# A change to a kernel

A Trainium2 kernel in Tile for eight cores. Each change is traced through the code before it is run; then its result is given, and at the end why.

## The inputs

From the reference program:

~~~python
kernel_name = 'mk_seq_preln_d1_jaxref_r8_d16aee'
_drawn_inputs = setup_float32
def setup_float32(seed: int=0):
    np.random.seed(seed)
    _w = jnp.asarray
    def _L0_attn_setup():
        import jax, jax.numpy as jnp
        import numpy as np
        LN_EPS = 1e-05
        def _phi(x):
            return jax.nn.elu(x) + 1.0
        key = jax.random.key(0)
        ks = jax.random.split(key, 5)
        B, N, D = (4, 1024, 128)
        s = 1.0 / np.sqrt(D)
        return {'H': jax.random.normal(ks[0], (B, N, D), dtype=jnp.float32), 'W_qkv': jax.random.normal(ks[1], (3 * D, D), dtype=jnp.float32) * s, 'b_qkv': jax.random.normal(ks[2], (3 * D,), dtype=jnp.float32) * 0.01, 'W_proj': jax.random.normal(ks[3], (D, D), dtype=jnp.float32) * s, 'b_proj': jax.random.normal(ks[4], (D,), dtype=jnp.float32) * 0.01, 'gamma': jnp.ones((D,), dtype=jnp.float32), 'beta': jnp.zeros((D,), dtype=jnp.float32)}
    _L0_attn_in = _L0_attn_setup()
    def _L0_ffn_setup():
        import jax, jax.numpy as jnp
        import numpy as np
        D_MODEL = 128
        HIDDEN = 512
        N_EXPERTS = 8
        TOP_K = 2
        key = jax.random.key(0)
        k_x, k_r, k_w1, k_w2 = jax.random.split(key, 4)
        x = jax.random.normal(k_x, (2, 128, D_MODEL), dtype=jnp.float32)
        Wr = jax.random.normal(k_r, (D_MODEL, N_EXPERTS), dtype=jnp.float32) * 0.02
        W1 = jax.random.normal(k_w1, (N_EXPERTS, D_MODEL, HIDDEN), dtype=jnp.float32) * 0.02
        W2 = jax.random.normal(k_w2, (N_EXPERTS, HIDDEN, D_MODEL), dtype=jnp.float32) * 0.02
        return {'x': x, 'Wr': Wr, 'W1': W1, 'W2': W2}
    _L0_ffn_in = _L0_ffn_setup()
    _d = {'L0_attn_H': _L0_attn_in['H'], 'L0_attn_W_qkv': _L0_attn_in['W_qkv'], 'L0_attn_b_qkv': _L0_attn_in['b_qkv'], 'L0_attn_W_proj': _L0_attn_in['W_proj'], 'L0_attn_b_proj': _L0_attn_in['b_proj'], 'L0_attn_gamma': _L0_attn_in['gamma'], 'L0_attn_beta': _L0_attn_in['beta'], 'L0_ffn_Wr': _L0_ffn_in['Wr'], 'L0_ffn_W1': _L0_ffn_in['W1'], 'L0_ffn_W2': _L0_ffn_in['W2']}
    _x0 = _d['L0_attn_H']
    _d['L0_attn_H'] = jax.random.normal(jax.random.fold_in(jax.random.key(0), 1), (16, 256, 128), dtype=_x0.dtype)
    del _x0
    return _d
def setup_float32(seed=0):
    import zlib
    import numpy as np
    out = dict(_drawn_inputs(seed))
    spreads = {'L0_attn_gamma': (1.0, 0.2), 'L0_attn_beta': (0.0, 0.1)}
    factors = {'L0_ffn_Wr': 4.756, 'L0_ffn_W1': 4.547, 'L0_ffn_W2': 4.492}
    for name, (base, spread) in spreads.items():
        noise = np.random.default_rng([zlib.crc32(name.encode()), seed]).standard_normal(out[name].shape)
        drawn = base * np.exp(spread * noise) if base else spread * noise
        out[name] = jnp.asarray(drawn.astype(out[name].dtype))
    for name, factor in factors.items():
        out[name] = (out[name] * factor).astype(out[name].dtype)
    return out
def setup_inputs():
    return {k: jnp.asarray(v).astype(jnp.bfloat16) for k, v in setup_float32(0).items()}
~~~

## The kernel

This version passes the check below.

~~~python
import numpy as np
import ml_dtypes
import concourse.tile as tile
import concourse.bass as bass
from concourse import mybir
from concourse.libnrt import PhysicalAddress, get_dma_mask_from_physical, logical_to_physical_core_id
BF = mybir.dt.bfloat16
F32 = mybir.dt.float32
F16 = mybir.dt.float16
I32 = mybir.dt.int32
ALU = mybir.AluOpType
ACT = mybir.ActivationFunctionType
AX = mybir.AxisListType
ET = mybir.EngineType
GROUP = [list(range(8))]
NS = 960
BIG = 12582912.0
def input_shard_spec():
    return {"L0_attn_H": (("core_a", "core_b", "hbm"), None, None)}
def _consts():
    p = np.arange(128)
    ident = np.eye(128)
    cen = ident - 1.0 / 128
    ltri = p[:, None] < p[None, :]
    h_row = p // 8
    h_col = (p // 8 % 4) * 4 + p // 32
    m = h_row[:, None] == h_col[None]
    e = np.arange(8)
    ehx = np.tile(np.concatenate([np.tile(e / 2.0, 4), -0.25 * np.ones(8)])[None], (128, 1))
    cb = np.concatenate([ident, cen, m, ltri, ehx], 1).astype(ml_dtypes.bfloat16)
    sel = np.zeros((128, 36))
    sel[p, p % 64 // 2] = 1
    sel[p, 32 + p // 64 * 2 + p % 2] = 1
    sel = sel.astype(ml_dtypes.bfloat16)
    mha = (p // 8 % 4)[:, None] == np.arange(4)[None]
    slot = p[:, None] + 128 * np.arange(8)[None]
    slot[64:, 7] -= 64
    k = np.arange(7)
    row = np.concatenate([
        64 + 64 * e,
        [0], np.full(8, -BIG - 1),
        (k[:, None] + 6 - e[None]).ravel(),
    ])
    cf = np.concatenate([mha, slot, np.tile(row[None], (128, 1))], 1).astype(np.float32)
    return cb, sel, cf
def kernel(tc, ins, outs):
    nc = tc.nc
    H, Wqkv, bqkv = ins["L0_attn_H"], ins["L0_attn_W_qkv"], ins["L0_attn_b_qkv"]
    Wp, bp = ins["L0_attn_W_proj"], ins["L0_attn_b_proj"]
    gamma, beta = ins["L0_attn_gamma"], ins["L0_attn_beta"]
    Wr, W1, W2 = ins["L0_ffn_Wr"], ins["L0_ffn_W1"], ins["L0_ffn_W2"]
    out = outs[0]
    V, S, G, PE = nc.vector, nc.scalar, nc.gpsimd, nc.tensor
    cb_np, sel_np, cf_np = _consts()
    cbd = nc.inline_tensor(cb_np, name="cbd")
    seld = nc.inline_tensor(sel_np, name="seld")
    cfd = nc.inline_tensor(cf_np, name="cfd")
    with (
        tc.sbuf_pool(name="sb", bufs=1) as sb,
        tc.manual_schedule(engines={ET.PE, ET.SP, ET.Activation, ET.DVE, ET.Pool}),
    ):
        def T(shape, dt, name):
            return sb.tile(shape, dt, name=name)
        S.preload_act_table_set("natural_log_exp_and_others")
        h_sb = T([128, 4, 128], BF, "h_sb")
        for b in range(2):
            nc.sync.dma_start(out=h_sb[b * 64:(b + 1) * 64], in_=H[b].rearrange("(t r) d -> r t d", t=4))
        cb = T([128, 552], BF, "cb")
        nc.sync.dma_start(out=cb[:], in_=cbd[:, :])
        wq_sb = T([128, 3, 128], BF, "wq_sb")
        nc.sync.dma_start(out=wq_sb[:], in_=Wqkv[:, :].rearrange("(s p) c -> p s c", p=128))
        wp_sb = T([128, 128], BF, "wp_sb")
        nc.sync.dma_start(out=wp_sb[:], in_=Wp[:, :])
        wr_sb = T([128, 8], BF, "wr_sb")
        nc.sync.dma_start(out=wr_sb[:], in_=Wr[:, :])
        ga_c = T([128, 1], BF, "ga_c")
        nc.sync.dma_start(out=ga_c[:], in_=gamma[:, None])
        cf = T([128, 85], F32, "cf")
        nc.sync.dma_start(out=cf[:], in_=cfd[:, :])
        be_b = T([128, 128], BF, "be_b")
        nc.sync.dma_start(out=be_b[:], in_=beta[None, :].to_broadcast([128, 128]))
        bp_c = T([128, 1], BF, "bp_c")
        nc.sync.dma_start(out=bp_c[:], in_=bp[:, None])
        be_c = T([128, 1], BF, "be_c")
        nc.sync.dma_start(out=be_c[:], in_=beta[:, None])
        ga_b = T([128, 128], BF, "ga_b")
        nc.sync.dma_start(out=ga_b[:], in_=gamma[None, :].to_broadcast([128, 128]))
        wall = T([128, 2, 8, 512], BF, "wall")
        wo = T([128, 7, 2, 512], BF, "wo")
        sel = T([128, 36], BF, "sel")
        for e, f in ((0, 3), (3, 6), (6, 8)):
            nc.sync.dma_start(out=wall[:, 0, e:f], in_=W1[e:f].rearrange("e p c -> p e c"))
        nc.sync.dma_start(out=sel[:], in_=seld[:, :])
        for e, f in ((0, 4), (4, 8)):
            nc.sync.dma_start(out=wall[:, 1, e:f].rearrange("p e (c d) -> p (e c) d", c=4), in_=W2[e:f].rearrange("e (c p) d -> p (e c) d", p=128))
        bqz = T([128, 384], BF, "bqz")
        V.memset(bqz[:], 0.0)
        zw = T([128, 512], BF, "zw")
        V.memset(zw[:], 0.0)
        V.memset(bqz[0:2, 0:256], 1.0)
        onesq = T([128, 128], BF, "onesq")
        V.memset(onesq[:], 1.0)
        ones16 = T([128, 128], F16, "ones16")
        V.memset(ones16[:], 1.0)
        vx = T([128, 4, 132], BF, "vx")
        V.memset(vx[:, :, 128:132], 1.0)
        lg = T([128, 4, 9], F32, "lg")
        V.memset(lg[:], -3e38)
        rst = T([128, 4, 9], F32, "rst")
        V.memset(rst[:], 0.0)
        V.memset(rst[:, :, 0:1], -3e38)
        eps = T([128, 1], F32, "eps")
        V.memset(eps[:], 1e-5)
        mone = T([128, 1], F32, "mone")
        V.memset(mone[:], -1.0)
        mo = T([128, 9], F32, "mo")
        V.memset(mo[:], 7.0)
        xg = T([128, 1024], BF, "xg")
        ysl = T([128, 8, 128], BF, "ysl")
        every = [T([128, 8, 256], BF, f"every{a}") for a in range(2)]
        G.dma_start(out=bqz[0:1, 256:384].rearrange("o (hb ha v) -> o hb ha v", hb=4, ha=4),
                    in_=bqkv[256:384].rearrange("(ha hb v) -> hb ha v", hb=4, ha=4)[None])
        G.dma_start(out=bqz[0:1, 0:256], in_=bqkv[None, 0:256])
        ioi = T([128, NS], I32, "ioi")
        G.iota(ioi[:], pattern=[[1, NS]], base=0, channel_multiplier=0)
        iof = T([128, NS], F16, "iof")
        G.tensor_copy(iof[:], ioi[:])
        ident, cen, mask, ltri, ehx = cb[:, 0:128], cb[:, 128:256], cb[:, 256:384], cb[:, 384:512], cb[:, 512:552]
        mha, slot = cf[:, 0:4], cf[:, 4:12]
        thr8, soff, k56 = cf[:, 12:20], cf[:, 20:29], cf[:, 29:85].rearrange("p (k e) -> p k e", k=7)
        pid = nc.partition_id(engines=[ET.SP, ET.Activation, ET.Pool])
        with tc.psum_pool(name="ps", bufs=1) as ps:
            def warm(n, tag, cols=256):
                wm = ps.tile([128, 512], F32, name=f"wm{nc.next_id()}", tag=tag)
                for _ in range(n):
                    PE.matmul(wm[:, 0:cols], lhsT=zw[:, 0:128], rhs=zw[:, 0:cols], start=True, stop=True)
            warm(13, "b1")
            HT_ps = ps.tile([128, 512], BF, name="HT_ps", tag="b2")
            for t in range(4):
                PE.transpose(HT_ps[:, t * 128:(t + 1) * 128], h_sb[:, t], ident)
            k_ps = [ps.tile([128, 2, 128], F32, name=f"k_ps{i}", tag=f"b{6 + i}") for i in range(2)]
            for i in range(2):
                PE.matmul(k_ps[i][:], lhsT=onesq[:], rhs=bqz[:, 128:256].unsqueeze(1).to_broadcast([128, 2, 128]), start=True, stop=False)
            wT_ps = ps.tile([128, 384], BF, name="wT_ps", tag="b1")
            for s in range(3):
                PE.transpose(wT_ps[:, s * 128:(s + 1) * 128], wq_sb[:, s], ident)
            wpz = T([128, 4, 128], BF, "wpz")
            wpv = wp_sb[:].rearrange("e (it ig i2 v) -> e it i2 ig v", it=2, ig=4, i2=2)
            def expand(eng, k):
                o, i = wpz[:, k].rearrange("p (a b c) -> p a b c", a=4, b=4), wpv[:, k // 2, k % 2].unsqueeze(2).to_broadcast([128, 4, 4, 8])
                eng.tensor_copy(o, i)
            st1 = T([128, 4, 6], F32, "st1")
            mv1 = T([128, 4, 2], F32, "mv1")
            r1 = T([128, 4], F32, "r1")
            xn = T([128, 4, 128], BF, "xn")
            for i in range(2):
                sl = slice(2 * i, 2 * i + 2)
                for t in (2 * i, 2 * i + 1):
                    V.bn_stats(st1[:, t], h_sb[:, t])
                for t in (2 * i, 2 * i + 1):
                    V.bn_aggr(mv1[:, t], st1[:, t])
                S.activation(r1[:, sl], mv1[:, sl, 1], ACT.Ln, bias=1e-5)
                S.activation(r1[:, sl], r1[:, sl], ACT.Exp, scale=-0.5)
            for k in range(4):
                expand(G, k)
            HT = T([128, 512], BF, "HT")
            for t in range(4):
                V.tensor_scalar(xn[:, t], h_sb[:, t], mv1[:, t, 0:1], r1[:, t:t + 1], op0=ALU.subtract, op1=ALU.mult)
            wT = T([128, 384], BF, "wT")
            S.copy(wT[:, 0:256], wT_ps[:, 0:256])
            S.copy(
                wT[:, 256:384].rearrange("p (hb ha v) -> p ha hb v", hb=4, ha=4),
                wT_ps[:, 256:384].rearrange("p (ha hb v) -> p ha hb v", hb=4, ha=4),
            )
            wc_ps = ps.tile([128, 8], F32, name="wc_ps", tag="b4")
            PE.matmul(wc_ps[:], lhsT=cen, rhs=wr_sb[:], start=True, stop=True)
            wrc = T([128, 8], F32, "wrc")
            S.copy(wrc[:], wc_ps[:])
            wz1_ps = ps.tile([128, 4, 128], F32, name="wz1_ps", tag="b0")
            wzb = T([128, 4, 128], BF, "wzb")
            gaf = T([128, 1], F32, "gaf")
            G.tensor_copy(gaf[:], ga_c[:])
            gm9 = T([128, 9], F32, "gm9")
            G.tensor_scalar(gm9[:, 8:9], gaf[:], 1.0 / 128, None, op0=ALU.mult)
            G.tensor_scalar(gm9[:, 0:8], wrc[:], gaf[:], None, op0=ALU.mult)
            gmb = T([128, 9], BF, "gmb")
            G.tensor_copy(gmb[:], gm9[:])
            gml = T([128, 9], BF, "gml")
            G.tensor_tensor(gml[:], gm9[:], gmb[:], op=ALU.subtract)
            wrh = T([128, 8], BF, "wrh")
            G.tensor_copy(wrh[:], wrc[:])
            wrl = T([128, 8], BF, "wrl")
            G.tensor_tensor(wrl[:], wrc[:], wrh[:], op=ALU.subtract)
            q1 = T([128, 4], F32, "q1")
            G.tensor_scalar(q1[:], r1[:], 1.0, None, op0=ALU.add)
            xT_ps = [ps.tile([128, 256], BF, name=f"xT_ps{i}", tag=f"b{5 - i}") for i in range(2)]
            xT = T([128, 512], BF, "xT")
            for t in range(2):
                PE.transpose(xT_ps[0][:, t * 128:(t + 1) * 128], xn[:, t], ident)
            for k in range(4):
                PE.matmul(wz1_ps[:, k], lhsT=wpz[:, k], rhs=cen, start=True, stop=True)
            for t in range(2):
                PE.transpose(xT_ps[1][:, t * 128:(t + 1) * 128], xn[:, 2 + t], ident)
            S.copy(xT[:, 0:256], xT_ps[0][:])
            V.tensor_copy(xT[:, 256:512], xT_ps[1][:])
            S.copy(wzb[:], wz1_ps[:])
            ek = T([128, 4, 128], BF, "ek")
            kk = T([128, 4, 128], BF, "kk")
            for t in range(4):
                PE.matmul(k_ps[t // 2][:, t % 2], lhsT=xT[:, t * 128:(t + 1) * 128], rhs=wT[:, 128:256], start=False, stop=t % 2 == 1)
            xv = xT[:].rearrange("p (t b r i) -> p b i t r", t=4, b=2, r=4)
            q_ps = [ps.tile([128, 256], F32, name=f"q_ps{b}", tag=f"b{1 - b}") for b in range(2)]
            for b in range(2):
                PE.matmul(q_ps[b][:], lhsT=bqz[:, 0:128], rhs=onesq[:].unsqueeze(1).to_broadcast([128, 2, 128]), start=True, stop=False)
                PE.matmul(q_ps[b][:], lhsT=wT[:, 0:128], rhs=xv[:, b], start=False, stop=True)
            R_ps = ps.tile([128, 9], F32, name="R_ps", tag="b4")
            PE.matmul(R_ps[:], lhsT=cen, rhs=gmb[:], start=True, stop=False)
            PE.matmul(R_ps[:], lhsT=cen, rhs=gml[:], start=False, stop=True)
            Rf = T([128, 9], F32, "Rf")
            Rb = T([128, 9], BF, "Rb")
            Rl = T([128, 9], BF, "Rl")
            v_ps = ps.tile([128, 4, 128], F32, name="v_ps", tag="b3")
            PE.matmul(v_ps[:], lhsT=onesq[:], rhs=bqz[:, 256:384].unsqueeze(1).to_broadcast([128, 4, 128]), start=True, stop=False)
            for t in range(4):
                PE.matmul(v_ps[:, t], lhsT=xT[:, t * 128:(t + 1) * 128], rhs=wT[:, 256:384], start=False, stop=t == 3)
            bsum = T([128, 1], F32, "bsum")
            V.tensor_reduce(bsum[:], be_b[:], axis=AX.X, op=ALU.add)
            wz1 = T([128, 4, 4, 128], BF, "wz1")
            wz3 = T([128, 4, 2, 4, 9], BF, "wz3")
            def masked(dst, src, ha):
                V.tensor_scalar(dst[:, ha], src, mha[:, ha:ha + 1], None, op0=ALU.mult)
            masked(wz1, wzb[:], 2)
            eqq = T([128, 512], BF, "eqq")
            qT = T([128, 512], BF, "qT")
            for i in range(2):
                sl = slice(2 * i, 2 * i + 2)
                S.activation(ek[:, sl], k_ps[i][:], ACT.Exp, bias=-1.0)
                V.scalar_tensor_tensor(kk[:, sl], k_ps[i][:], 1.0, ek[:, sl], op0=ALU.max, op1=ALU.min)
            for b in range(2):
                sl = slice(b * 256, b * 256 + 256)
                S.activation(eqq[:, sl], q_ps[b][:], ACT.Exp, bias=-1.0)
            S.copy(vx[:, :, 0:128], v_ps[:])
            S.copy(Rf[:], R_ps[:])
            S.copy(Rb[:], R_ps[:])
            g_ps = [ps.tile([128, 132], F32, name=f"g_ps{b}", tag=f"b{5 - b}") for b in range(2)]
            k1_ps = [ps.tile([128, 1], F32, name=f"k1_ps{b}", tag=f"b{6 + b}") for b in range(2)]
            for t in range(4):
                for b in range(2):
                    PE.matmul(k1_ps[b][:], lhsT=kk[b * 64:(b + 1) * 64, t], rhs=vx[b * 64:(b + 1) * 64, t, 128:129], start=t == 0, stop=t == 3)
            mhab = T([128, 4], BF, "mhab")
            G.tensor_copy(mhab[:], mha)
            G.tensor_tensor(wz1[:, 0], wzb[:], mhab[:, 0:1].unsqueeze(2).to_broadcast([128, 4, 128]), op=ALU.mult)
            kden = T([128, 2, 128], BF, "kden")
            kvbd = T([128, 2, 128], BF, "kvbd")
            for b in range(2):
                sl = slice(b * 256, b * 256 + 256)
                V.scalar_tensor_tensor(qT[:, sl], q_ps[b][:], 1.0, eqq[:, sl], op0=ALU.max, op1=ALU.min)
                V.tensor_scalar(kden[:, b], mask, k1_ps[b][:], None, op0=ALU.mult)
            masked(wz1, wzb[:], 3)
            D_ps = [ps.tile([128, 4, 4, 16], F32, name=f"D_ps{b}", tag=("b6", "b1")[b]) for b in range(2)]
            U_ps = [ps.tile([128, 4, 4, 16], F32, name=f"U_ps{b}", tag=("b7", "b3")[b]) for b in range(2)]
            rinv = T([128, 2, 2, 128], F32, "rinv")
            oT = T([128, 4, 2, 64], BF, "oT")
            qv = qT[:].rearrange("p (b it ig i2 j) -> p b ig it i2 j", b=2, it=2, ig=4, i2=2)
            def heads(dst, w_, b):
                for hb in range(4):
                    for ig in range(4):
                        PE.matmul(dst[b][ig * 32:ig * 32 + 32, :, hb, :].rearrange("p (a c) j -> p a c j", a=2), lhsT=w_[:, b, hb * 32:hb * 32 + 32],
                                  rhs=qv[:, b, ig], start=True, stop=True)
            def flat(x, its):
                return x[:, its.start * 2:its.stop * 2].rearrange("p k hb j -> p k (hb j)")
            both = slice(0, 2)
            heads(D_ps, kden, 0)
            for t in range(4):
                for b in range(2):
                    PE.matmul(g_ps[b][:, 0:128], lhsT=kk[b * 64:(b + 1) * 64, t], rhs=vx[b * 64:(b + 1) * 64, t, 0:128], start=t == 0, stop=t == 3)
            heads(D_ps, kden, 1)
            G.tensor_tensor(Rl[:], Rf[:], Rb[:], op=ALU.subtract)
            def rv(b, its):
                return rinv[:, b, its].rearrange("p i (k c) -> p (i k) c", k=2)
            S.activation(rv(0, both), flat(D_ps[0], both), ACT.Ln)
            S.activation(rv(0, both), rv(0, both), ACT.Exp, scale=-1.0)
            S.activation(rv(1, both), flat(D_ps[1], both), ACT.Ln)
            for it in range(2):
                S.activation(rv(1, slice(it, it + 1)), rv(1, slice(it, it + 1)), ACT.Exp, scale=-1.0)
            for b in range(2):
                V.tensor_tensor(kvbd[:, b], g_ps[b][:, 0:128], mask, op=ALU.mult)
            wz3_ps = ps.tile([128, 4, 9], F32, name="wz3_ps", tag="b6")
            for k in range(4):
                PE.matmul(wz3_ps[:, k], lhsT=wpz[:, k], rhs=Rb[:], start=True, stop=False)
                PE.matmul(wz3_ps[:, k], lhsT=wpz[:, k], rhs=Rl[:], start=False, stop=True)
            heads(U_ps, kvbd, 0)
            heads(U_ps, kvbd, 1)
            P1 = [(ps.tile([128, len(ts), 128], F32, name=f"P1{ts[0]}", tag=tag), ts) for tag, ts in (("b0", [0]), ("b5", [1]), ("b4", [2, 3]))]
            P3 = ps.tile([128, 4, 9], F32, name="P3", tag="b1")
            bpl = bp_c[:].to_broadcast([128, 128])
            d, ts = P1[0]
            PE.matmul(d[:], lhsT=bpl, rhs=cen.unsqueeze(1).to_broadcast([128, len(ts), 128]), start=True, stop=False)
            for d, ts in P1[1:]:
                PE.matmul(d[:], lhsT=bpl, rhs=cen.unsqueeze(1).to_broadcast([128, len(ts), 128]), start=True, stop=False)
            for n, r in enumerate((Rb[:], Rl[:])):
                PE.matmul(P3[:], lhsT=bpl, rhs=r.unsqueeze(1).to_broadcast([128, 4, 9]), start=n == 0, stop=False)
            lgb = T([128, 4, 8], F32, "lgb")
            wz3b = T([128, 2, 36], BF, "wz3b")
            V.tensor_copy(wz3b[:, 0], wz3_ps[:].rearrange("p k c -> p (k c)"))
            V.tensor_tensor(wz3b[:, 1], wz3_ps[:].rearrange("p k c -> p (k c)"), wz3b[:, 0], op=ALU.subtract)
            for b, its in ((0, both), (1, slice(0, 1)), (1, slice(1, 2))):
                V.scalar_tensor_tensor(oT[:, its.start * 2:its.stop * 2, b], rv(b, its), 1e6, flat(U_ps[b], its), op0=ALU.min, op1=ALU.mult)
            masked(wz1, wzb[:], 1)
            for a in range(4):
                S.activation(wz3[:, a].rearrange("p l k c -> p (l k c)"), wz3b[:].rearrange("p l c -> p (l c)"), ACT.Copy, scale=mha[:, a:a + 1])
            S.copy(HT[:], HT_ps[:])
            for i, ks in ((2, (0, 1)), (0, (0, 1)), (2, (2, 3)), (0, (2, 3)), (1, (0, 1, 2, 3))):
                d, ts = P1[i]
                for k in ks:
                    PE.matmul(d[:], lhsT=oT[:, k].rearrange("p b c -> p (b c)"), rhs=wz1[:, ts[0]:ts[-1] + 1, k], start=False, stop=k == 3)
            for hl in range(2):
                for k in range(4):
                    PE.matmul(P3[:], lhsT=oT[:, k].rearrange("p b c -> p (b c)"), rhs=wz3[:, :, hl, k], start=False, stop=hl == 1 and k == 3)
            lb_ps = ps.tile([128, 5, 8], F32, name="lb_ps", tag="b2")
            for t in range(4):
                for n, r in enumerate((wrh, wrl)):
                    PE.matmul(lb_ps[:, t], lhsT=HT[:, t * 128:(t + 1) * 128], rhs=r[:], start=n == 0, stop=n == 1)
            for n, r in enumerate((wrh, wrl)):
                PE.matmul(lb_ps[:, 4], lhsT=be_c[:].to_broadcast([128, 128]), rhs=r[:], start=n == 0, stop=n == 1)
            base = T([128, 4, 128], F32, "base")
            G.tensor_tensor(base[:], h_sb[:], q1[:].unsqueeze(2).to_broadcast([128, 4, 128]), op=ALU.mult)
            mr = T([128, 4], F32, "mr")
            G.tensor_tensor(mr[:], mv1[:, :, 0], r1[:], op=ALU.mult)
            G.tensor_tensor(base[:], base[:], mr[:].unsqueeze(2).to_broadcast([128, 4, 128]), op=ALU.subtract)
            G.tensor_tensor(base[:], base[:], be_b[:].unsqueeze(1).to_broadcast([128, 4, 128]), op=ALU.add)
            bmean = T([128, 1], F32, "bmean")
            G.tensor_scalar(bmean[:], bsum[:], 1.0 / 128, None, op0=ALU.mult)
            mub = T([128, 4], F32, "mub")
            G.tensor_scalar(mub[:], mv1[:, :, 0], bmean[:], None, op0=ALU.add)
            st2 = T([128, 2, 6], F32, "st2")
            mv2 = T([128, 4, 2], F32, "mv2")
            junk = T([128, 4, 129], BF, "junk")
            r2 = T([128, 4], F32, "r2")
            g1 = T([128, 4, 128], F32, "g1")
            for t in range(2):
                V.bn_stats(st2[:, t], P1[2][0][:, t])
            for t in range(2):
                V.bn_aggr(mv2[:, 2 + t], st2[:, t])
            warm(2, "b6")
            for t in range(2):
                S.activation(junk[:, t, 0:128], P1[t][0][:, 0], ACT.Square, scale=128 ** -0.5, accum_out=mv2[:, t, 1:2])
            S.activation(r2[:], mv2[:, :, 1], ACT.Ln, bias=1e-5)
            S.activation(r2[:], r2[:], ACT.Exp, scale=-0.5)
            def gammas(i):
                d, ts = P1[i]
                V.tensor_tensor(g1[:, ts[0]:ts[-1] + 1], d[:], ga_b[:].unsqueeze(1).to_broadcast([128, len(ts), 128]), op=ALU.mult)
            gammas(2)
            V.tensor_tensor(lgb[:], lb_ps[:, 0:4], q1[:].unsqueeze(2).to_broadcast([128, 4, 8]), op=ALU.mult)
            def gamma(t, c):
                V.tensor_tensor(g1[:, t, c * 64:c * 64 + 64], P1[t][0][:, 0, c * 64:c * 64 + 64], ga_b[:, c * 64:c * 64 + 64], op=ALU.mult)
            gamma(0, 0)
            V.tensor_tensor(lgb[:], lgb[:], lb_ps[:, 4].unsqueeze(1).to_broadcast([128, 4, 8]), op=ALU.add)
            lgv = lg[:, :, 1:9]
            V.tensor_tensor(lgv, P3[:, :, 0:8], r2[:].unsqueeze(2).to_broadcast([128, 4, 8]), op=ALU.mult)
            mu = T([128, 4], F32, "mu")
            V.tensor_tensor(mu[:], P3[:, :, 8], r2[:], op=ALU.mult)
            V.tensor_tensor(lgv, lgv, lgb[:], op=ALU.add)
            gamma(0, 1)
            seen = T([128, 4, 9], F32, "seen")
            V.tensor_tensor_scan(seen[:].rearrange("p a b -> p (a b)"), rst[:].rearrange("p a b -> p (a b)"), lg[:].rearrange("p a b -> p (a b)"), 0.0, op0=ALU.add, op1=ALU.max)
            xs = T([128, 4, 128], F32, "xs")
            gamma(1, 0)
            m1 = seen[:, :, 8]
            eq = T([128, 4, 9], F32, "eq")
            V.tensor_tensor(eq[:], seen[:], m1.unsqueeze(2).to_broadcast([128, 4, 9]), op=ALU.is_equal)
            gamma(1, 1)
            oh = T([128, 4, 8], BF, "oh")
            V.tensor_tensor(oh[:], eq[:, :, 1:9], eq[:, :, 0:8], op=ALU.subtract)
            t1 = T([128, 2, 128], F32, "t1")
            xm = T([128, 4, 128], F32, "xm")
            xc = T([128, 4, 128], BF, "xc")
            ss3 = T([128, 4], F32, "ss3")
            r3 = T([128, 4], F32, "r3")
            me = T([128, 4], F32, "me")
            for t in (2, 3):
                S.activation(t1[:, t - 2], g1[:, t], ACT.Copy, scale=r2[:, t:t + 1])
                G.tensor_tensor(xs[:, t], t1[:, t - 2], base[:, t], op=ALU.add)
            def residual(t):
                V.scalar_tensor_tensor(xs[:, t], g1[:, t], r2[:, t:t + 1], base[:, t], op0=ALU.mult, op1=ALU.add)
            residual(0)
            residual(1)
        with tc.psum_pool(name="fps", bufs=1, reuse_waits="tile") as fp:
            def warm(n, tag, cols=256):
                wm = fp.tile([128, 512], F32, name=f"wm{nc.next_id()}", tag=tag)
                for _ in range(n):
                    PE.matmul(wm[:, 0:cols], lhsT=zw[:, 0:128], rhs=zw[:, 0:cols], start=True, stop=True)
            rk = fp.tile([128, 5, 8], F32, name="rk", tag="rk")
            PE.matmul(rk[:].rearrange("p a b -> p (a b)"), lhsT=onesq[:], rhs=ehx, start=True, stop=False)
            warm(5, "pr")
            for u in range(4):
                PE.matmul(rk[:, u + 1:5], lhsT=onesq[:], rhs=oh[:, u].unsqueeze(1).to_broadcast([128, 4 - u, 8]), start=False, stop=False)
            PE.matmul(rk[:, 0:4], lhsT=ltri, rhs=oh[:], start=False, stop=True)
            warm(8, "pr")
            V.tensor_scalar(mo[:, 1:9], rk[:, 4], 0.9985 / 64, BIG, op0=ALU.mult, op1=ALU.add)
            ge = T([128, 4, 8], F32, "ge")
            V.tensor_tensor(ge[:], rk[:, 0:4], thr8.unsqueeze(1).to_broadcast([128, 4, 8]), op=ALU.is_ge)
            cum = T([128, 9], F32, "cum")
            V.tensor_tensor_scan(cum[:], soff, mo[:], 0.0, op0=ALU.add, op1=ALU.add)
            G.tensor_tensor(mu[:], mu[:], mub[:], op=ALU.add)
            G.tensor_tensor(me[:], mu[:], mu[:], op=ALU.mult)
            X = T([128, 2, 2, 128], F32, "X")
            xd = tc.dram_tile([2, 4, 64, 128], F32, name="xd")
            for b in range(2):
                nc.sync.dma_start(out=xd[b].rearrange("t r d -> r t d"), in_=xs[b * 64:b * 64 + 64])
            G.tensor_tensor(xm[:, 2:4], xs[:, 2:4], mu[:, 2:4].unsqueeze(2).to_broadcast([128, 2, 128]), op=ALU.subtract)
            for t in (2, 0, 1, 3):
                S.activation(junk[:, t, 0:128], xs[:, t], ACT.Square, scale=128 ** -0.5, accum_out=ss3[:, t:t + 1])
            V.tensor_tensor(ge[:], ge[:], oh[:], op=ALU.mult)
            ro = T([128, 4, 16], F32, "ro")
            V.tensor_tensor(ro[:, :, 0:8], rk[:, 0:4], oh[:], op=ALU.mult)
            V.scalar_tensor_tensor(ro[:, :, 8:16], cum[:, 0:8].unsqueeze(1).to_broadcast([128, 4, 8]), 64.0, ge[:], op0=ALU.mult, op1=ALU.mult)
            le = T([128, 7, 8], F32, "le")
            V.tensor_tensor(le[:], cum[:, 1:9].unsqueeze(1).to_broadcast([128, 7, 8]), k56, op=ALU.is_le)
            pos = T([128, 4], F32, "pos")
            V.tensor_reduce(pos[:], ro[:], axis=AX.X, op=ALU.add)
            V.tensor_tensor(ss3[:], ss3[:], me[:], op=ALU.subtract)
            S.activation(r3[:], ss3[:], ACT.Ln, bias=1e-5)
            pos16 = T([128, 4], F16, "pos16")
            S.copy(pos16[:], pos[:])
            S.activation(r3[:], r3[:], ACT.Exp, scale=-0.5)
            G.tensor_tensor(xm[:, 0], xs[:, 0], mu[:, 0:1].to_broadcast([128, 128]), op=ALU.subtract)
            for t in (2, 0):
                S.activation(xc[:, t], xm[:, t], ACT.Copy, scale=r3[:, t:t + 1])
            G.tensor_tensor(xc[:, 3], xm[:, 3], r3[:, 3:4].to_broadcast([128, 128]), op=ALU.mult)
            posd = tc.dram_tile([4, 128], F16, name="posd")
            nc.sync.dma_start(out=posd[:].rearrange("t p -> p t"), in_=pos16[:])
            S.preload_act_table_set("gelu_and_others")
            P_ = [T([128, NS], BF, f"P{t}") for t in range(4)]
            part = (slice(0, 256), slice(256, 512), slice(512, 768), slice(768, NS))
            xg_ps = [fp.tile([128, p_.stop - p_.start], F32, name=f"xg_ps{i}", tag=("x0", "x1", "y0", "pr")[i]) for i, p_ in enumerate(part)]
            def w(layer, tl, c):
                return wall[:, layer, tl, c * 128:c * 128 + 128] if tl < 8 else wo[:, tl - 8, layer, c * 128:c * 128 + 128]
            h_ps, hT = {}, {}
            def layer1(pr, act=True):
                n = 2 if pr < 7 else 1
                h_ps[pr] = fp.tile([128, 4, 128], F32, name=f"h_ps{pr}", tag={2: "sp", 5: "x0", 6: "rk", 7: "sp"}.get(pr, "h"), bufs=1 if pr in (2, 5, 6, 7) else 2)
                hT[pr] = T([128, 4, 128], BF, f"hT{pr}")
                for q in range(n):
                    for c in range(4):
                        PE.matmul(h_ps[pr][:, c, q * 64:q * 64 + 64], lhsT=w(0, 2 * pr + q, c), rhs=xg[:, pr * 128 + q * 64:pr * 128 + q * 64 + 64], start=True, stop=True)
                if act:
                    gelu(pr)
            def gelu(pr):
                n = 2 if pr < 7 else 1
                S.activation(hT[pr][:, :, 0:64 * n], h_ps[pr][:, :, 0:64 * n], ACT.Gelu)
            def layer2(pr0):
                ys = [fp.tile([128, 2 if pr0 < 6 else 1, 128], F32, name=f"y_ps{pr0}{i}", tag="h" if i else ("x1", "y0", "pr", "x1")[pr0 // 2], bufs=1 + i) for i in range(1 if pr0 < 6 else 2)]
                for i, pr in enumerate((pr0, pr0 + 1)):
                    y = ys[0][:, i] if pr0 < 6 else ys[i][:, 0]
                    for c in range(4) if pr < 7 else ():
                        for q in range(2):
                            PE.matmul(y[q * 64:q * 64 + 64], lhsT=hT[pr][:, c, q * 64:q * 64 + 64], rhs=w(1, 2 * pr + q, c), start=c == 0, stop=c == 3)
                    for c in (0, 2, 1, 3) if pr == 7 else ():
                        PE.matmul(y[c // 2 * 64:c // 2 * 64 + 64], lhsT=hT[pr][:, c, 0:64], rhs=w(1, 14, c), start=c % 2 == 0, stop=c % 2 == 1)
                if pr0 < 4:
                    V.tensor_copy(ysl[:, pr0:pr0 + 2], ys[0][:])
                elif pr0 < 6:
                    S.copy(ysl[:, pr0:pr0 + 2], ys[0][:])
                else:
                    S.copy(ysl[:, 6], ys[0][:, 0])
                    S.copy(ysl[:, 7], ys[1][:, 0])
            def scatter(i, ts=(2, 3, 0, 1)):
                sp = part[i] if i < 2 else slice(512, NS)
                for t in ts:
                    V.tensor_scalar(P_[t][:, sp], iof[:, sp], pos[:, t:t + 1], None, op0=ALU.is_equal)
            def gather(i, ts):
                for t in ts:
                    PE.matmul(xg_ps[i][:], lhsT=xc[:, t], rhs=P_[t][:, part[i]], start=t == 2, stop=t == 1)
            def slots(eng, i, lo, hi):
                (eng.copy if eng is S else eng.tensor_copy)(xg[:, lo:hi], xg_ps[i][:, lo - part[i].start:hi - part[i].start])
            PT = [T([128, 512], BF, f"PT{s}") for s in range(8)]
            def perm(eng, pr, bs=slice(0, 2)):
                eng.tensor_scalar(PT[pr][:].rearrange("q (b t r) -> q b t r", b=2, t=4)[:, bs], prow[:].rearrange("q (t b r) -> q b t r", t=4, b=2)[:, bs], slot[:, pr:pr + 1], None, op0=ALU.is_equal)
            def unsort(prs, a, ss=(0, 1)):
                for s in ss:
                    for pr in prs:
                        for q in range(2):
                            o = a * 256 + q * 128 + s
                            PE.matmul(out_ps[2 * a + s][q * 64:q * 64 + 64], lhsT=PT[pr][:, o:a * 256 + q * 128 + 128:2], rhs=ysl[:, pr], start=pr == 0, stop=pr == 7)
            scatter(0, (2,))
            eoff = T([128, 7], F32, "eoff")
            V.tensor_reduce(eoff[:], le[:], axis=AX.X, op=ALU.add)
            scatter(0, (3,))
            eoi = T([128, 7], I32, "eoi")
            V.tensor_scalar(eoi[:], eoff[:], 7.0, None, op0=ALU.min)
            scatter(0, (0,))
            V.tensor_scalar(xc[:, 1], xs[:, 1], mu[:, 1:2], r3[:, 1:2], op0=ALU.subtract, op1=ALU.mult)
            scatter(0, (1,))
            prow = T([128, 512], F16, "prow")
            for k in (0, 2, 1, 3):
                if k == 2:
                    reg = nc.sync.value_load(eoi[0:1, k:k + 1], min_val=0, max_val=7)
                    nc.sync.dma_start(out=wo[:, k].unsqueeze(2), in_=wall[:, :, bass.ds(reg, 1)])
                    nc.sync.dma_start(out=prow[:], in_=posd[:].rearrange("t p -> (t p)")[None, :].to_broadcast([128, 512]))
                else:
                    reg = G.value_load(eoi[0:1, k:k + 1], min_val=0, max_val=7)
                    G.tensor_copy(wo[:, k].unsqueeze(2), wall[:, :, bass.ds(reg, 1)])
            nc.sync.dma_start(out=X[:].rearrange("p b s d -> p b (s d)"), in_=xd[:].rearrange("b t (x s) d -> (t x) b (s d)", s=2))
            scatter(1, (2, 3, 0))
            gather(0, (2, 3, 0, 1))
            slots(V, 0, 0, 128)
            slots(S, 0, 128, 256)
            scatter(1, (1,))
            gather(1, (2, 3, 0))
            layer1(0)
            gather(1, (1,))
            slots(S, 1, 256, 512)
            scatter(2, (2,))
            gather(2, (2,))
            gather(3, (2,))
            layer1(1)
            scatter(2, (3, 0, 1))
            _, regs = nc.values_load_multi_w_load_instructions(eoi[0:1, 4:7], engines=[ET.DVE], min_val=0, max_val=7)
            def own(k):
                V.tensor_copy(wo[:, k].unsqueeze(2), wall[:, :, bass.ds(regs[k - 4], 1)])
            for t in (3, 0):
                gather(2, (t,))
                gather(3, (t,))
            gather(2, (1,))
            own(4)
            own(5)
            slots(V, 2, 512, 640)
            slots(V, 2, 640, 768)
            layer1(2, False)
            gather(3, (1,))
            slots(V, 3, 768, 960)
            gelu(2)
            layer1(3)
            own(6)
            lg2 = T([128, 4, 8], F32, "lg2")
            m2 = T([128, 4], F32, "m2")
            z = T([128, 4], F32, "z")
            zb = T([128, 4], BF, "zb")
            zp = T([128, 4], F32, "zp")
            zs = T([128, 4, 32], BF, "zs")
            layer1(4)
            layer1(5)
            layer1(6, False)
            V.scalar_tensor_tensor(lg2[:], oh[:], -1e30, lgv, op0=ALU.mult, op1=ALU.add)
            perm(V, 0)
            V.tensor_reduce(m2[:], lg2[:], axis=AX.X, op=ALU.max)
            perm(V, 1)
            V.tensor_tensor(z[:], m1, m2[:], op=ALU.subtract)
            perm(V, 2)
            V.tensor_tensor(z[:], z[:], r3[:], op=ALU.mult)
            S.activation(z[:], z[:], ACT.Tanh, scale=0.5)
            gelu(6)
            layer1(7)
            perm(G, 7)
            G.tensor_scalar(zb[:], z[:], 0.5, 0.5, op0=ALU.mult, op1=ALU.add)
            G.tensor_tensor(zs[:], sel[:, 0:32].unsqueeze(1).to_broadcast([128, 4, 32]), zb[:].unsqueeze(2).to_broadcast([128, 4, 32]), op=ALU.mult)
            layer2(0)
            perm(V, 3, slice(0, 1))
            perm(V, 4, slice(0, 1))
            layer2(2)
            perm(V, 5, slice(0, 1))
            perm(V, 6, slice(0, 1))
            layer2(4)
            for pr in range(3, 7):
                perm(V, pr, slice(1, 2))
            layer2(6)
            out_ps = [fp.tile([128, 128], F32, name=f"out_ps{t}", tag=g) for t, g in enumerate(("rk", "x0", "sp", "y0"))]
            zp_ps = fp.tile([128, 4], F32, name="zp_ps", tag="pr")
            unsort(range(6), 0, (0,))
            unsort(range(4), 0, (1,))
            for q in range(2):
                PE.matmul(zp_ps[q * 64:q * 64 + 64], lhsT=zs[:, 2 * q:2 * q + 2].rearrange("p t x -> p (t x)"), rhs=sel[:, 32:36], start=True, stop=True)
            S.copy(zp[:], zp_ps[:])
            unsort((6, 7), 0, (0,))
            unsort(range(4, 8), 0, (1,))
            unsort(range(8), 1)
            res = [T([128, 2, 128], BF, f"res{a}") for a in range(2)]
            for k in range(4):
                V.scalar_tensor_tensor(res[k // 2][:, k % 2], out_ps[k][:], zp[:, k:k + 1], X[:, k // 2, k % 2], op0=ALU.mult, op1=ALU.add)
            pieces = [(0, (0, 2)), (0, (2, 4)), (0, (4, 6)), (0, (6, 8)), (1, (0, 4)), (1, (4, 8))]
            with tc.collective(replica_groups=GROUP, shared_outs=[e[:] for e in every], sems=len(pieces)) as cc:
                for arm in tc.SwitchCoreId([ET.Pool], n=256):
                    rank = arm.logical % 8
                    me = arm.pa.phys
                    route = []
                    for r in range(8):
                        src = logical_to_physical_core_id(arm.logical - rank + r, arm.node_id_4, trn_type="TRN2")
                        dst = logical_to_physical_core_id(arm.logical - rank, arm.node_id_4, trn_type="TRN2")
                        route.append((src, dst, get_dma_mask_from_physical(src, dst)))
                    src, dst, mask = route[rank]
                    assert src == me, (src, me)
                    to = PhysicalAddress.from_phys(dst, node_id=arm.node_id_4)
                    for k, (b, who) in enumerate(pieces):
                        n = 256 if rank else 16
                        if rank in range(*who):
                            cc.remote_dma(every[b][:, rank, 0:n], res[b][:].rearrange("p s d -> p (s d)")[:, 0:n], remote_sem=cc.sems[k],
                                          pid=to.pnc, routing_id=to.rid, dma_engine_mask=mask)
                    if rank == 0:
                        for k, (b, who) in enumerate(pieces):
                            cc.wait_inc(cc.sems[k], sum(bin(route[r][2]).count("1") for r in range(*who)), acquire=[every[b][:, max(who[0], 1):who[1]]])
            ov = out.rearrange("(r b) (y s) d -> b y r (s d)", r=8, b=2, s=2)
            with tc.If(pid == 0):
                for b, eng in ((0, nc.scalar), (1, nc.gpsimd)):
                    eng.dma_start(out=ov[b, :, 0], in_=res[b][:].rearrange("p s d -> p (s d)"))
                for b, who in pieces:
                    r = slice(max(who[0], 1), who[1])
                    nc.sync.dma_start(out=ov[b, :, r], in_=every[b][:, r])
~~~

## The check

Each version is built for the chip and then run in the instruction-level simulator with its race detector on. The run must end, and the outputs must be finite and agree with the reference within bounds. A version can fail by a data race, a semaphore race, a deadlock, NaN or inf, wrong values, a read of memory that it has not written, or a refusal by the build. The simulator fills memory that was never written with NaN and refuses most reads of bytes that still belong to an earlier tile. Tile gives a tile its slot at its first write; tiles of one tag take their slots in the order in which the code first writes them, while other ready work may be reordered; a deadlock over slots is found when the kernel is built.

## Change 1, to the kernel above

~~~diff
--- before.py
+++ after.py
@@ -274,21 +274,18 @@
             for t in range(4):
                 for b in range(2):
                     PE.matmul(g_ps[b][:, 0:128], lhsT=kk[b * 64:(b + 1) * 64, t], rhs=vx[b * 64:(b + 1) * 64, t, 0:128], start=t == 0, stop=t == 3)
+            G.tensor_tensor(Rl[:], Rf[:], Rb[:], op=ALU.subtract)
+            wz3_ps = ps.tile([128, 4, 9], F32, name="wz3_ps", tag="b6")
+            for k in range(4):
+                PE.matmul(wz3_ps[:, k], lhsT=wpz[:, k], rhs=Rb[:], start=True, stop=False)
+                PE.matmul(wz3_ps[:, k], lhsT=wpz[:, k], rhs=Rl[:], start=False, stop=True)
             heads(D_ps, kden, 1)
-            G.tensor_tensor(Rl[:], Rf[:], Rb[:], op=ALU.subtract)
             def rv(b, its):
                 return rinv[:, b, its].rearrange("p i (k c) -> p (i k) c", k=2)
             S.activation(rv(0, both), flat(D_ps[0], both), ACT.Ln)
             S.activation(rv(0, both), rv(0, both), ACT.Exp, scale=-1.0)
-            S.activation(rv(1, both), flat(D_ps[1], both), ACT.Ln)
-            for it in range(2):
-                S.activation(rv(1, slice(it, it + 1)), rv(1, slice(it, it + 1)), ACT.Exp, scale=-1.0)
             for b in range(2):
                 V.tensor_tensor(kvbd[:, b], g_ps[b][:, 0:128], mask, op=ALU.mult)
-            wz3_ps = ps.tile([128, 4, 9], F32, name="wz3_ps", tag="b6")
-            for k in range(4):
-                PE.matmul(wz3_ps[:, k], lhsT=wpz[:, k], rhs=Rb[:], start=True, stop=False)
-                PE.matmul(wz3_ps[:, k], lhsT=wpz[:, k], rhs=Rl[:], start=False, stop=True)
             heads(U_ps, kvbd, 0)
             heads(U_ps, kvbd, 1)
             P1 = [(ps.tile([128, len(ts), 128], F32, name=f"P1{ts[0]}", tag=tag), ts) for tag, ts in (("b0", [0]), ("b5", [1]), ("b4", [2, 3]))]
@@ -302,14 +299,21 @@
                 PE.matmul(P3[:], lhsT=bpl, rhs=r.unsqueeze(1).to_broadcast([128, 4, 9]), start=n == 0, stop=False)
             lgb = T([128, 4, 8], F32, "lgb")
             wz3b = T([128, 2, 36], BF, "wz3b")
-            V.tensor_copy(wz3b[:, 0], wz3_ps[:].rearrange("p k c -> p (k c)"))
-            V.tensor_tensor(wz3b[:, 1], wz3_ps[:].rearrange("p k c -> p (k c)"), wz3b[:, 0], op=ALU.subtract)
+            wz3f = T([128, 36], F32, "wz3f")
+            S.copy(wz3b[:, 0], wz3_ps[:].rearrange("p k c -> p (k c)"))
+            S.copy(wz3f[:], wz3_ps[:].rearrange("p k c -> p (k c)"))
+            S.copy(HT[:], HT_ps[:])
+            base = T([128, 4, 128], F32, "base")
+            G.tensor_tensor(base[:], h_sb[:], q1[:].unsqueeze(2).to_broadcast([128, 4, 128]), op=ALU.mult)
+            mr = T([128, 4], F32, "mr")
+            G.tensor_tensor(mr[:], mv1[:, :, 0], r1[:], op=ALU.mult)
+            G.tensor_tensor(wz3b[:, 1], wz3f[:], wz3b[:, 0], op=ALU.subtract)
+            V.reciprocal(rv(1, both), flat(D_ps[1], both))
             for b, its in ((0, both), (1, slice(0, 1)), (1, slice(1, 2))):
                 V.scalar_tensor_tensor(oT[:, its.start * 2:its.stop * 2, b], rv(b, its), 1e6, flat(U_ps[b], its), op0=ALU.min, op1=ALU.mult)
             masked(wz1, wzb[:], 1)
             for a in range(4):
                 S.activation(wz3[:, a].rearrange("p l k c -> p (l k c)"), wz3b[:].rearrange("p l c -> p (l c)"), ACT.Copy, scale=mha[:, a:a + 1])
-            S.copy(HT[:], HT_ps[:])
             for i, ks in ((2, (0, 1)), (0, (0, 1)), (2, (2, 3)), (0, (2, 3)), (1, (0, 1, 2, 3))):
                 d, ts = P1[i]
                 for k in ks:
@@ -323,10 +327,6 @@
                     PE.matmul(lb_ps[:, t], lhsT=HT[:, t * 128:(t + 1) * 128], rhs=r[:], start=n == 0, stop=n == 1)
             for n, r in enumerate((wrh, wrl)):
                 PE.matmul(lb_ps[:, 4], lhsT=be_c[:].to_broadcast([128, 128]), rhs=r[:], start=n == 0, stop=n == 1)
-            base = T([128, 4, 128], F32, "base")
-            G.tensor_tensor(base[:], h_sb[:], q1[:].unsqueeze(2).to_broadcast([128, 4, 128]), op=ALU.mult)
-            mr = T([128, 4], F32, "mr")
-            G.tensor_tensor(mr[:], mv1[:, :, 0], r1[:], op=ALU.mult)
             G.tensor_tensor(base[:], base[:], mr[:].unsqueeze(2).to_broadcast([128, 4, 128]), op=ALU.subtract)
             G.tensor_tensor(base[:], base[:], be_b[:].unsqueeze(1).to_broadcast([128, 4, 128]), op=ALU.add)
             bmean = T([128, 1], F32, "bmean")
@@ -483,12 +483,12 @@
                         for q in range(2):
                             o = a * 256 + q * 128 + s
                             PE.matmul(out_ps[2 * a + s][q * 64:q * 64 + 64], lhsT=PT[pr][:, o:a * 256 + q * 128 + 128:2], rhs=ysl[:, pr], start=pr == 0, stop=pr == 7)
-            scatter(0, (2,))
             eoff = T([128, 7], F32, "eoff")
             V.tensor_reduce(eoff[:], le[:], axis=AX.X, op=ALU.add)
-            scatter(0, (3,))
+            scatter(0, (2,))
             eoi = T([128, 7], I32, "eoi")
             V.tensor_scalar(eoi[:], eoff[:], 7.0, None, op0=ALU.min)
+            scatter(0, (3,))
             scatter(0, (0,))
             V.tensor_scalar(xc[:, 1], xs[:, 1], mu[:, 1:2], r3[:, 1:2], op0=ALU.subtract, op1=ALU.mult)
             scatter(0, (1,))
~~~

### Trace

1. The diff, in order.
- Hunk 1: `Rl` and the eight `wz3_ps` matmuls (tag b6) move ahead of `heads(D_ps, kden, 1)`. The `Ln`/`Exp` pair that filled `rv(1, ...)` goes.
- Hunk 2: the `wz3b` split moves from Vector to `S.copy` twice plus a GpSimd subtract, through new `wz3f` [128,36] F32. `S.copy(HT)`, `base` and `mr` come earlier. `V.reciprocal` fills `rv(1, both)` from `D_ps[1]` (b1). The old `HT` line goes.
- Hunk 3: the old `base`/`mr` lines go.
- Hunk 4: `eoff` and `eoi` now precede `scatter(0,(2,))` and `scatter(0,(3,))` respectively.

2. Tag b6 holds, by first write, `k_ps0`, `k1_ps0`, `D_ps0`, `wz3_ps`, then `warm(2, "b6")`. `wz3_ps` is now first written in the code before `S.activation(rv(0, both), flat(D_ps[0], both), ACT.Ln)`, the only reader of `D_ps0`. Can the slot be freed? A release depends on all accessors, so the first `wz3_ps` matmul waits for that `Ln`. The `Ln` needs `heads(D_ps, kden, 0)`, 16 matmuls earlier on PE. On ScalarE it follows `S.copy(Rf)` and `S.copy(Rb)`, which need `R_ps`, earlier still. No edge leads from the `Ln` to a later PE instruction, so the engine queues contain no cycle here.

3. The same matmuls read `Rl`. GpSimd reaches it after `mhab` and `wz1[:, 0]`, which need `wzb`; its inputs are `Rf` and `Rb`. All come from earlier work. `wpz` was filled by `expand(G, k)`. Each k runs start=True then start=False on columns 9k to 9k+8. A later start clears the bank's bits but leaves finished data, so the results for k=0 through k=3 survive.

4. Tag b1: `q_ps0`, `D_ps1`, then `P3`. `P3` is first written by the `bpl` matmuls, in the code before `V.reciprocal(rv(1, both), flat(D_ps[1], both))`. Does Vector need `P3` before that reciprocal? Its predecessors are the two `kvbd` products, needing `g_ps`, whose matmuls precede `wz3_ps` on PE. The reciprocal itself needs `heads(D_ps, kden, 1)`, before `heads(U_ps...)` and `P3`. Thus PE waits at `P3`, Vector finishes the read, and b1 is freed. Again acyclic.

5. The remaining queue order: ScalarE does `Ln`, `Exp`, `wz3b[:, 0]`, `wz3f`, `HT`, then four `wz3` copies. The copies wait for GpSimd's `wz3b[:, 1]`. GpSimd runs `base`, `mr`, then that subtract, needing `wz3f` and `wz3b[:, 0]`, already issued on ScalarE. `base` and `mr` use `h_sb`, `q1`, `mv1`, `r1`, all earlier. The two engines do not wait in a ring.

6. Legality: the GpSimd subtract reads `wz3f` and `wz3b` in SBUF only; the PSUM reads went to ScalarE, which may read PSUM. The Trainium skill's PSUM page bars GpSimd from PSUM, and the move honours this. F32 minus BF into BF matches the shapes [128,36]. The reciprocal has one PSUM input and writes fp32 SBUF.

7. Shapes and values: `flat(D_ps[1], both)` is [128,4,64]; `rv(1, both)` turns [128,2,128] into [128,4,64]. The 4 `hb` by 4 `ig` writes cover all partitions and columns of `D_ps1`, so no byte is unwritten. Denominators are sums of positive features (`min(max(x,1),exp)`), which the removed `Ln` also required. A direct 1/D equals exp(-ln D) up to rounding. The later `min 1e6` remains. `rinv` for b=1 is written whole before the stt operations for `slice(0,1)` and `slice(1,2)`.

8. `wz3f` adds 160 bytes per partition (144 of data, padded to a multiple of 32). `wz3b[:, 1]` is still value minus its rounded bf16, as before. `warm(2, "b6")` waits for the two copies of `wz3_ps`; neither copy depends on that warm. `lb_ps` in b2 waits for the copy of `HT`, now sooner.

9. Hunk 4: `eoff` reads `le`, already written by Vector; `eoi` reads `eoff`. `value_load(eoi...)` comes later. The four scatters write separate `P_[t]`, and t=2, 3, 0, 1 all precede `gather(0, ...)`. Only timing moves.

10. Riskiest are the two slot handovers whose old reader stands after the new writer in the code. They close because each reader depends only on earlier PE work and releases depend on all accessors. A residual doubt is the builder's treatment of such crossings under `manual_schedule`; printed lines show no cycle. The forecast is a pass, with a build-time slot deadlock the next most likely result.

Verdict before the run: it passes the check (chance of passing: 74 in 100).

### Result

The version passed the check.

## Why change 1 passed

A near version read memory that it had not written, or went out of bounds:

~~~text
concourse.bass_interp.WorkerFailure: Worker process crashed during simulation: 1 (exit code 1), 2 (exit code 1), 3 (exit code 1), 4 (exit code 1), 5 (exit code 1), 6 (exit code 1), 7 (exit code 1), 8 (exit code 1)
Worker 1 raised RuntimeError: Attempt to read data for sbuf tensor wz3b_428 (id: 69) accessed memory that's partially uninitialized
(The other workers' errors are in this exception's `raised`, and on stderr.)
~~~

From that version to this one:

~~~diff
--- before.py
+++ after.py
@@ -304,4 +304,9 @@
             S.copy(wz3f[:], wz3_ps[:].rearrange("p k c -> p (k c)"))
             S.copy(HT[:], HT_ps[:])
+            base = T([128, 4, 128], F32, "base")
+            G.tensor_tensor(base[:], h_sb[:], q1[:].unsqueeze(2).to_broadcast([128, 4, 128]), op=ALU.mult)
+            mr = T([128, 4], F32, "mr")
+            G.tensor_tensor(mr[:], mv1[:, :, 0], r1[:], op=ALU.mult)
+            G.tensor_tensor(wz3b[:, 1], wz3f[:], wz3b[:, 0], op=ALU.subtract)
             V.reciprocal(rv(1, both), flat(D_ps[1], both))
             for b, its in ((0, both), (1, slice(0, 1)), (1, slice(1, 2))):
@@ -323,9 +328,4 @@
             for n, r in enumerate((wrh, wrl)):
                 PE.matmul(lb_ps[:, 4], lhsT=be_c[:].to_broadcast([128, 128]), rhs=r[:], start=n == 0, stop=n == 1)
-            base = T([128, 4, 128], F32, "base")
-            G.tensor_tensor(base[:], h_sb[:], q1[:].unsqueeze(2).to_broadcast([128, 4, 128]), op=ALU.mult)
-            mr = T([128, 4], F32, "mr")
-            G.tensor_tensor(mr[:], mv1[:, :, 0], r1[:], op=ALU.mult)
-            G.tensor_tensor(wz3b[:, 1], wz3f[:], wz3b[:, 0], op=ALU.subtract)
             G.tensor_tensor(base[:], base[:], mr[:].unsqueeze(2).to_broadcast([128, 4, 128]), op=ALU.subtract)
             G.tensor_tensor(base[:], base[:], be_b[:].unsqueeze(1).to_broadcast([128, 4, 128]), op=ALU.add)
~~~

The easiest place to break was the split of `wz3_ps`. Vector used to write both halves of `wz3b`; now ScalarE writes `wz3b[:, 0]` and `wz3f`, and GpSimd writes `wz3b[:, 1]` from them. The four `S.activation(wz3[:, a]...)` copies read all of `wz3b`.

Tile takes dependencies from accesses already traced, so a read waits only for writers that stand above it in the code. Here `G.tensor_tensor(wz3b[:, 1], wz3f[:], wz3b[:, 0], op=ALU.subtract)` stands above the copies, and each copy waits for it.

In the near version that line stood below the copies and the `P3` and `lb_ps` matmuls. The copies then had no writer of `wz3b[:, 1]` to wait for, and 36 of the 72 columns were unwritten. The message says so: `wz3b_428` "partially uninitialized". It names no reader; the first copy is the likely one.

The PSUM handovers hold as well. `wz3_ps` takes b6 after `D_ps0`, whose `Ln` needs only earlier PE work. `P3` takes b1 after `D_ps1`, whose `V.reciprocal` needs only `heads(D_ps, kden, 1)`. GpSimd reads `wz3f` in SBUF, which meets the Trainium skill's PSUM rule that GpSimd cannot access PSUM.

On a chip. No chip run of this version is shown, and a pass in the simulator leaves that open.

The trace in hindsight. The forecast was right. Step 5 decided it, though thinly: it says the `wz3` copies "wait for GpSimd's `wz3b[:, 1]`" without giving the reason, that the subtract is written above them.

Step 2 has a count that is false if read as a distance: "`heads(D_ps, kden, 0)`, 16 matmuls earlier on PE". That call is itself 16 matmuls, and the 8 `g_ps` matmuls stand between it and `wz3_ps`, so its last one is 9 instructions before the first `wz3_ps` matmul and its first 24 before. The acyclic finding does not depend on it.

Step 2 also says "No edge leads from the `Ln` to a later PE instruction", which is false. The first `wz3_ps` matmul waits for that `Ln` through b6, as the step itself says, and the result reaches the `P1` matmuls through `oT`. There is no cycle because the `Ln` needs no PE instruction later than `heads(D_ps, kden, 0)`.

Three smaller slips change nothing. The "`Ln`/`Exp` pair" of step 1 is one `Ln` and two `Exp` instructions. In step 3 only `wz1[:, 0]` needs `wzb`, since `mhab` copies `mha`. Step 4's list for b1 leaves out the first `warm` tile and `wT_ps`, which come before `q_ps0`.

Step 10 rested partly on unseen builder behaviour; the pass settles its doubt for the b6 and b1 crossings, in the build and simulator only.

To carry over. When a tile's writes are split over engines and moved, check that every partial write stands in the code above the first read of the whole tile, because in Tile a read waits only for writers traced before it.
